# A change to a kernel

A Trainium2 kernel in raw Bass. Each change is traced through the code before it is run; then its result is given, and at the end why.

## The inputs

The reference program's inputs, by name, type and shape:

~~~text
x: float32 [3125, 256]
src: int32 [50000]
dst: int32 [50000]
edge_attr_2: float32 [50000, 2]
L0_gnn_W1: float32 [256, 128]
L0_gnn_b1: float32 [128]
L0_gnn_W2: float32 [128, 256]
L0_gnn_b2: float32 [256]
L1_gnn_W_forward: float32 [64, 256]
L1_gnn_W_reverse: float32 [64, 256]
L1_gnn_attn_forward: float32 [1, 4, 64]
L2_gnn_W0: float32 [256, 256]
L2_gnn_al0: float32 [4, 64]
L2_gnn_ar0: float32 [4, 64]
L2_gnn_W1: float32 [256, 256]
L2_gnn_al1: float32 [4, 64]
L2_gnn_ar1: float32 [4, 64]
L2_gnn_W2: float32 [256, 256]
L2_gnn_al2: float32 [4, 64]
L2_gnn_ar2: float32 [4, 64]
L3_gnn_W: float32 [256, 256]
L3_gnn_att_src: float32 [4, 64]
L3_gnn_att_dst: float32 [4, 64]
L3_gnn_bias: float32 [256]
~~~

## The kernel

This version passes the check below. Parts that the changes do not touch are left out, as marked.

~~~python
from contextlib import ExitStack
import concourse.bass as bass
from concourse import mybir
from concourse.alu_op_type import AluOpType as ALU
ACT = mybir.ActivationFunctionType
AX = mybir.AxisListType
F32 = mybir.dt.float32
F16 = mybir.dt.float16
BF16 = mybir.dt.bfloat16
I32 = mybir.dt.int32
U32 = mybir.dt.uint32
RMAX = bass.bass_isa.ReduceOp.max
P = 128
N = 3125
E = 50000
NB = -(-N // P)
NP = NB * P
T = 392
GT = 14
G = T // GT
SLOTS = 4
RING = GT // 2
TC = T // 4
PAD_ROWS = -(-P * T // NP)
TAB = (NP + PAD_ROWS) * NP
ZD = 8
ZW = TAB // P // ZD
H = 4
D = 64
# ... lines 30 to 34 left out
    def __init__(self, sem, n=0):
        self.sem, self.n = sem, n
# ... lines 37 to 45 left out
class Scope:
# ... lines 47 to 59 left out
    def sb(self, name, shape, dt):
        return self.ctx.enter_context(self.nc.sbuf_tensor(f"{self.tag}_{name}", shape, dt))
    def ps(self, name, shape, dt=F32):
        return self.ctx.enter_context(self.nc.psum_tensor(f"{self.tag}_{name}", shape, dt))
    def sem(self, name):
        self.sems.append(self.nc.alloc_semaphore(f"{self.tag}_{name}"))
        return self.sems[-1]
    def pool_dma_sem(self, name):
        return self.nc.alloc_semaphore(f"{self.tag}_{name}")
# ... lines 69 to 74 left out
LG = 16
NLG = 26
TILES = LG * NLG
# ... lines 78 to 81 left out
PLANE = [0, 0, 1, 2, 2, 2, 3, 3, 3]
class Records:
    def __init__(self, nc, ctx):
        self.dram = nc.dram_tensor("records", (P * TILES, 4), F32).ap()
        self.by_matmul = nc.dram_tensor("records_by_matmul", (P, 4 * TILES), F32).ap()
        self.rec = ctx.enter_context(nc.sbuf_tensor("rec", [P, T, 4], F32))
        self.place = ctx.enter_context(nc.sbuf_tensor("place", [P, T], U32))
        self.tile_block = ctx.enter_context(nc.sbuf_tensor("tile_block", [P, TILES], I32))
# ... lines 90 to 92 left out
def scatter_records(pool, records, n):
    for t in range(records.next, min(records.next + n, SCATTERED)):
        pool.indirect_dma_start(out=records.dram, out_offset=bass.IndirectOffsetOnAxis(records.place[:, t:t + 1], 0),
                                in_=records.rec[:, t, :], in_offset=None).then_inc(records.scattered, 16)
    records.next = min(records.next + n, SCATTERED)
NG = 5
BG = NB // NG
def normalise(nc, tag, x, h, records=None):
    with ExitStack() as ctx:
        s = Scope(nc, ctx, tag)
        stats = s.sb("stats", [P, NB, 6], F32)
        mv = s.sb("mv", [P, NB, 2], F32)
        sd = s.sb("sd", [P, NB], F32)
        rstd = s.sb("rstd", [P, NB], F32)
        shift = s.sb("shift", [P, NB], F32)
        eps = s.sb("eps", [P, 1], F32)
        eps_set, stats_ready, mv_ready = s.sem("eps_set"), s.sem("stats_ready"), s.sem("mv_ready")
        sd_ready, rstd_ready, shift_ready, h_done = (s.sem(n) for n in ("sd_ready", "rstd_ready", "shift_ready", "h_done"))
# ... lines 111 to 118 left out
        def _(dve):
            dve.memset(eps[:], 1e-5).then_inc(eps_set, 1)
            for g in range(NG + 1):
                if g < NG:
                    for b in range(g * BG, (g + 1) * BG):
                        dve.bn_stats(stats[:, b, :], x[:, b, :]).then_inc(stats_ready, 1)
                    dve.wait_ge(stats_ready, (g + 1) * BG)
                    for b in range(g * BG, (g + 1) * BG):
                        dve.bn_aggr(mv[:, b, :], stats[:, b, :]).then_inc(mv_ready, 1)
                if g >= 1:
                    at = group(g - 1)
                    dve.wait_ge(sd_ready, g)
                    dve.reciprocal(rstd[:, at], sd[:, at]).then_inc(rstd_ready, 1)
                    dve.wait_ge(rstd_ready, g)
                    dve.scalar_tensor_tensor(shift[:, at], mv[:, at, 0], -1.0, rstd[:, at], ALU.mult, ALU.mult).then_inc(shift_ready, 1)
        @block.scalar
        def _(act):
            act.wait_ge(eps_set, 1)
            for g in range(NG + 1):
                if g < NG:
                    act.wait_ge(mv_ready, (g + 1) * BG)
                    act.activation(sd[:, group(g)], mv[:, group(g), 1], ACT.Sqrt, bias=eps[:, 0:1]).then_inc(sd_ready, 1)
                if g >= 1:
                    act.wait_ge(shift_ready, g)
                    for b in range((g - 1) * BG, g * BG):
                        act.activation(h[:, b, :], x[:, b, :], ACT.Relu, bias=shift[:, b:b + 1],
                                       scale=rstd[:, b:b + 1]).then_inc(h_done, 1)
            act.wait_ge(h_done, NB)
UN = 4
def project(nc, tag, h, kk, weights, width, out, ident, stacked=None, loaded=None, shared=None,
            added=False, biased=None, records=None):
    full = width + (2 * H if shared is not None else 0)
    with ExitStack() as ctx:
# ... lines 152 to 156 left out
        turned = s.sb("turned", [P, UN, kk * P], F32)
# ... lines 158 to 162 left out
        turn_ready, turn_copied, made, taken = (s.sem(n) for n in (
# ... lines 164 to 176 left out
        def _(pool):
            if biased:
                pool.wait_ge(bias_in, 16)
                for g in range(NG):
                    rows = biased[0][:, g * BG:(g + 1) * BG, :]
                    pool.tensor_tensor(rows, rows, bias_all[:].to_broadcast([P, BG, 256]), ALU.add).then_inc(bias_added, 1)
                pool.wait_ge(bias_added, NG)
# ... lines 184 to 186 left out
        def _(pe):
            if stacked:
                pe.wait_ge(w_in, 48)
                for k in range(kk):
                    last = pe.transpose(ps_o[:, 0, k * P:(k + 1) * P], raw[:, k * P:(k + 1) * P], ident[:])
                last.then_inc(w_turned, 1)
            for n in range(NB + 2):
                if n < NB:
                    if n >= UN:
                        pe.wait_ge(turn_copied, n - UN + 1)
                    for k in range(kk):
                        last = pe.transpose(ps_t[:, n % UN, k * P:(k + 1) * P], h[:, n, k * P:(k + 1) * P], ident[:])
                    last.then_inc(turn_ready, 1)
# ... lines 200 to 204 left out
                if n >= 2:
                    b = n - 2
                    pe.wait_ge(turn_copied, b + 1)
                    if b >= UN:
                        pe.wait_ge(taken, b - UN + 1)
                    for k in range(kk):
                        last = pe.matmul(ps_o[:, b % UN, 0:full], turned[:, b % UN, k * P:(k + 1) * P], w[:, k, :],
                                         start=(k == 0), stop=(k == kk - 1))
                    last.then_inc(made, 1)
        @block.scalar
        def _(act):
            for n in range(NB):
                act.wait_ge(turn_ready, n + 1)
                if n >= UN:
                    act.wait_ge(made, n - UN + 1)
                act.copy(turned[:, n % UN, :], ps_t[:, n % UN, 0:kk * P]).then_inc(turn_copied, 1)
        @block.vector
        def _(dve):
            if stacked:
# ... lines 224 to 227 left out
                for k in range(2):
                    dve.tensor_tensor(products[:, k].rearrange("p c (h d) -> p c h d", h=H),
                                      w[:, :, k * D:(k + 1) * D].rearrange("p c (o d) -> p c o d", o=1).to_broadcast(by_head),
                                      vectors[:, 0, :].rearrange("p (o h d) -> p o h d", o=1, h=H).to_broadcast(by_head),
                                      ALU.mult).then_inc(w_multiplied, 1)
# ... lines 233 to 237 left out
            for n in range(NB):
                dve.wait_ge(made, n + 1)
                if added:
                    dve.wait_ge(bias_added, n // BG + 1)
                    dve.tensor_tensor(out[:, n, 0:full], out[:, n, 0:full], ps_o[:, n % UN, 0:full], ALU.add).then_inc(taken, 1)
                else:
                    dve.tensor_copy(out[:, n, 0:full], ps_o[:, n % UN, 0:full]).then_inc(taken, 1)
            dve.wait_ge(taken, NB)
def adjacency(nc, src, dst, attr, table, table_zero, zeros, room, room2, key_rows, ident, dinv, records, nodes, nodes_loaded):
    with ExitStack() as ctx:
# ... lines 248 to 254 left out
        after = s.sb("after", [P, P], BF16)
# ... lines 256 to 269 left out
        nothing = s.sb("nothing", [P, TILES], BF16)
# ... lines 271 to 274 left out
        ps_deg = s.ps("ps_deg", [P, 512])
        ps_c = s.ps("ps_c", [P, 2, 512])
        ps = [ps_c[:, u % 2, u // 2 * 64:u // 2 * 64 + 2 * GT] for u in range(SLOTS)]
        ps_s = s.ps("ps_s", [P, 4, 512])
        ps_t = ps_s[:, 0, :].rearrange("p (c q) -> p c q", c=4)
        ps_r = ps_s[:, 1:3, :]
        at = s.sb("at", [P, T, 2], F32)
        empty = s.sb("empty", [P, TILES], F32)
        of_block = room[:].rearrange("p b f -> p (b f)").bitcast(F16)[:, 0:NB * T].rearrange("p (b t) -> p b t", b=NB)
        upto = zeros[:, 0:NB * T]
        some = s.sb("some", [P, BG, T], F32)
        partial = s.sb("partial", [P, T], F32)
        place_f = s.sb("place_f", [P, T], F32)
        place_i, slot, tile = (room[:].rearrange("p b f -> p (b f)").bitcast(I32)[:, NB * 256 - (k + 1) * T:NB * 256 - k * T] for k in range(3))
        held = s.sb("held", [P, NB], F16)
        held_f = s.sb("held_f", [P, NB], F32)
        total_i = s.sb("total_i", [P, NB], I32)
        tiles = s.sb("tiles", [P, NB], F32)
        before = s.sb("before", [P, NB], F32)
        ends_t = s.sb("ends_t", [NB, 1], F32)
        tile_i = s.sb("tile_i", [P, TILES], I32)
# ... lines 296 to 302 stand in the diff
        number16 = s.sb("number16", [P, P], F16)
        tile16 = s.sb("tile16", [P, TILES], F16)
        room16, zeros16 = room[:].rearrange("p b f -> p (b f)").bitcast(BF16), zeros[:].bitcast(BF16)
        ONE = SORT * VALUES * P
# ... lines 307 to 309 left out
        ordered = room[:].rearrange("p b f -> p (b f)")[:, 0:4 * TILES]
        spot_ready, tile_ready, weighted_ready, sort_used, ordered_ready, ordered_out = (s.sem(n) for n in (
            "spot_ready", "tile_ready", "weighted_ready", "sort_used", "ordered_ready", "ordered_out"))
        attr_in, empty_set, empty_out, step_s, held_ready, held_summed, ends_ready, ends_turned, beyond_ready, beyond_summed, ranked = (
            s.sem(n) for n in ("attr_in", "empty_set", "empty_out", "step", "held_ready", "held_summed", "ends_ready", "ends_turned",
# ... lines 315 to 320 stand in the diff
                 "edges_in", "keys_ready", "keys_turned", "keys_copied", "keys_out", "consts_set", "pair_set", "same_ready",
                 "same_used", "own_ready", "counted", "picked", "cells_ready", "values_ready", "cells_free", "row_free",
                 "pool_pass", "act_pass", "sp_pass", "pe_pass"))
        numbers_set, places_set, away_ready, hot_p_ready, hot_b_ready, hot_used, rooted, dinv_ready = (
# ... lines 325 to 329 left out
        def _(sync):
            sync.dma_start(src_i[:], src).then_inc(edges_in, 16)
            sync.dma_start(dst_i[:], dst).then_inc(edges_in, 16)
            sync.dma_start(at[:], attr.rearrange("p (t c) -> p t c", c=2)).then_inc(attr_in, 16)
# ... lines 334 to 349 left out
        def _(pool):
            pool.memset(ident[:], 0.0).then_inc(ident_set, 1)
            pool.wait_ge(ident_set, 1)
            pool.affine_select(out=ident[:], in_=ident[:], compare_op=ALU.not_equal, fill=1.0, base=0,
# ... lines 354 to 362 left out
            pool.wait_ge(table_zero, ZD * 16)
            def group(n, u):
# ... lines 365 to 368 left out
                for k in range(GT):
                    pool.indirect_dma_start(out=table.rearrange("(w o) -> w o", o=1),
# ... lines 371 to 382 left out
            for n in range(PLAIN_TURNS * SLOTS, G):
                group(n, n % SLOTS)
                scatter_records(pool, records, 2)
                landed(n)
        @block.tensor
        def _(pe):
# ... lines 389 to 391 left out
            pe.wait_ge(ident_set, 2)
            for c in range(4):
                last = pe.transpose(ps_t[0:TC, c, :], key[:, c * TC:(c + 1) * TC], ident[:])
            last.then_inc(keys_turned, 1)
# ... lines 396 to 401 stand in the diff
                pe.matmul(ps_r[:, 1, 0:NB], every[:], held[:], start=True, stop=True).then_inc(held_summed, 1)
                pe.wait_ge(ends_ready, 1)
                pe.transpose(ps_r[0:NB, 0, 0:P], records.ends[:], ident[:]).then_inc(ends_turned, 1)
                pe.wait_ge(beyond_ready, 1)
                pe.matmul(ps_r[:, 1, 0:TILES], every[0:NB, :], beyond[:], start=True, stop=True).then_inc(beyond_summed, 1)
            equal, earlier = pair[:, 1:3], pair[:, 2:4]
            def sort_some(u, lo, hi):
                for a in range(lo, min(hi, SORT * VALUES)):
                    k, c = divmod(a, VALUES)
                    last = pe.matmul(ps_s[:, PLANE[c], 0:TILES], weighted[u % 2][:, k, c, :], tile_hot[u % 2][:, k, :], start=False, stop=True,
                                     skip_group_check=True)
                    if a == SORT * VALUES - 1:
                        last.then_inc(sort_used, 1)
# ... lines 415 to 419 left out
            def turn(i, sorting=False):
                for u in range(SLOTS):
# ... lines 422 to 426 left out
                    for half in range(2):
                        for r in range(RING):
# ... lines 429 to 431 left out
                            for k in range(j, GT):
                                last = pe.matmul(ps[u][:, 2 * k:2 * k + 2], same[:, r * GT + k, :], equal,
                                                 start=(j == 0 and k == 0), stop=False, skip_group_check=True)
                            last.then_inc(same_used, 1)
# ... lines 436 to 439 left out
                        for r in range(RING):
                            k = half * RING + r
                            last = pe.matmul(ps[u][:, 2 * k:2 * k + 2], own[:, half, r, :], earlier, start=False,
                                             stop=(half == 1), skip_group_check=True)
                    last.then_inc(counted, 1)
# ... lines 445 to 448 left out
                    for k in range(GT):
                        last = pe.matmul(ps_deg[:, 0:NB], hot_p[:, u % 2, k, :], hot_b[:, u % 2, k, :], start=False, stop=True,
                                         skip_group_check=True)
                    last.then_inc(hot_used, 1)
# ... lines 453 to 457 left out
            for plane in range(4):
                pe.matmul(ps_s[:, plane, 0:TILES], nothing[:, 0:P], nothing[:], start=True, stop=True, skip_group_check=True)
            with pe.Fori(2, CELL_TURNS) as i:
                turn(i, sorting=True)
            sort_operands(G - 8 + 1)
# ... lines 463 to 476 stand in the diff
            def weigh(v, m, t):
                act.wait_ge(spot_ready, m)
                act.sem_inc(act_pass, 1)
                act.wait_ge(sort_used, m)
                act.sem_inc(act_pass, 1)
                for k in range(SORT):
                    for c in range(VALUES):
                        last = act.activation(weighted[v][:, k, c, :], spot_hot[v][:, k, :], ACT.Copy, scale=values[:, c, bass.ds(t + k, 1)])
                last.then_inc(weighted_ready, 1)
            def turn(i, sorting=False):
                for u in range(SLOTS):
# ... lines 488 to 490 left out
                    for k in range(GT):
                        last = act.activation(away[:, u % 2, k, :], number[:], ACT.Abs, bias=minus_p[:, bass.ds(n * GT + k, 1)])
                    last.then_inc(away_ready, 1)
                    act.wait_ge(away_ready, n + 1)
                    act.sem_inc(act_pass, 1)
                    act.activation(hot_p[:, u % 2], away[:, u % 2], ACT.Relu, bias=one[:, 0:1], scale=-1.0).then_inc(hot_p_ready, 1)
                    act.wait_ge(cells_ready, i * SLOTS + u + 1)
                    act.sem_inc(act_pass, 1)
                    act.copy(value[:, u, :], ps[u][:, 0:2 * GT:2]).then_inc(values_ready, 1)
# ... lines 500 to 503 left out
            weigh(0, 1, 0)
            with act.Fori(2, CELL_TURNS) as i:
                turn(i, sorting=True)
            act.wait_ge(hot_used, 2 + G)
# ... lines 508 to 515 stand in the diff
            dve.memset(pair[:], 1.0).then_inc(pair_set, 1)
            dve.wait_ge(pair_set, 1)
            dve.memset(pair[:, 2:3], 0.0).then_inc(pair_set, 1)
            dve.wait_ge(edges_in, 32)
            dve.scalar_tensor_tensor(out=key[:], in0=src_i[:], scalar=float(NP), in1=dst_i[:], op0=ALU.mult,
# ... lines 521 to 532 left out
            dve.tensor_scalar(minus_p[:], p_i[:], -1.0, None, ALU.mult).then_inc(places_set, 1)
            dve.wait_ge(places_set, 2)
            dve.tensor_tensor(node_b[:], dst_i[:], minus_p[:], ALU.add).then_inc(places_set, 1)
            dve.wait_ge(places_set, 3)
            dve.wait_ge(numbers_set, 6)
            dve.tensor_scalar(node_b[:], node_b[:], 1.0 / P, None, ALU.mult).then_inc(places_set, 1)
# ... lines 539 to 544 stand in the diff
            dve.sem_inc(own_ready, 1)
            def cells(n, u):
                ts = bass.ds(n * GT, GT)
                dve.wait_ge(counted, 1 + n + 1)
                dve.wait_ge(cells_free, n + 1)
                dve.scalar_tensor_tensor(pick[:, u, :], onward[:, u, :], -1.0, ps[u][:, 1:2 * GT:2], ALU.add, ALU.is_gt).then_inc(picked, 1)
                dve.wait_ge(picked, n * 2 + 1)
                dve.tensor_tensor(pick[:, u, :], pick[:, u, :], spare[:, ts], ALU.mult).then_inc(picked, 1)
# ... lines 553 to 558 left out
            def sort_blocks():
                dve.wait_ge(attr_in, 16)
                step.add(dve.tensor_copy(records.rec[:, :, 0].bitcast(I32), src_i[:]))
                step.add(dve.tensor_copy(records.rec[:, :, 2:4], at[:]))
                link(dve.tensor_scalar(place_f[:], dst_i[:], float(N), -256.0, ALU.is_ge, ALU.mult))
# ... lines 564 to 569 left out
                dve.wait_ge(table_zero, ZD * 16)
                for b in range(NB):
                    step.add(dve.tensor_tensor_scan(upto[:, b * T:(b + 1) * T], ones[:, 0:1].to_broadcast([P, T]), of_block[:, b, :], 0.0,
                                                    ALU.mult, ALU.add))
                dve.wait_ge(step.sem, step.n)
            def rank():
# ... lines 576 to 579 left out
                link(dve.tensor_tensor_scan(records.ends[:], ones[:, 0:1].to_broadcast([P, NB]), tiles[:], 0.0, ALU.mult, ALU.add))
                link(dve.tensor_copy(before[:], ps_r[:, 0, 0:NB]))
                link(dve.tensor_tensor(tiles[:], records.ends[:], tiles[:], ALU.subtract))
                link(dve.scalar_tensor_tensor(before[:], tiles[:], float(P), before[:], ALU.mult, ALU.add))
# ... lines 584 to 589 left out
                for g in range(NG):
                    for k in range(BG):
                        b = g * BG + k
                        step.add(dve.scalar_tensor_tensor(some[:, k, :], counts[:, b, :], before[:, b:b + 1], of_block[:, b, :], ALU.add, ALU.mult))
                    dve.wait_ge(step.sem, step.n)
                    link(dve.tensor_reduce((place_f if g == 0 else partial)[:], some[:].rearrange("p b t -> p t b"), AX.X, ALU.add))
# ... lines 596 to 600 left out
                link(dve.scalar_tensor_tensor(records.place[:], slot, float(TILES), tile, ALU.mult, ALU.add))
                late = slice(SCATTERED, T)
# ... lines 603 to 608 left out
                for c in range(2):
                    first, second, third = (values[:, 3 + 3 * c + k, :] for k in range(3))
                    link(dve.tensor_copy(part16[:], at[:, late, c]))
                    link(dve.tensor_copy(first, part16[:]))
                    link(dve.tensor_tensor(third, at[:, late, c], first, ALU.subtract))
# ... lines 614 to 618 left out
            def hot_of(v, m, t):
                dve.wait_ge(sort_used, m)
                for k in range(SORT):
                    last = dve.tensor_scalar(spot_hot[v][:, k, :], number16[:], spot[:, bass.ds(t + k, 1)], None, ALU.is_equal)
                last.then_inc(spot_ready, 1)
                for k in range(SORT):
                    last = dve.tensor_scalar(tile_hot[v][:, k, :], tile16[:], tile_f[:, bass.ds(t + k, 1)], None, ALU.is_equal)
                last.then_inc(tile_ready, 1)
            def turn(i, sorting=False):
                for u in range(SLOTS):
                    n = i * SLOTS + u
                    dve.wait_ge(row_in[u], i * 16 + 16)
                    for half in range(2):
# ... lines 632 to 643 left out
                        dve.tensor_tensor(own[:, half], diagonal, after[:].rearrange("p (o q) -> p o q", o=1).to_broadcast([P, RING, P]),
                                          ALU.mult).then_inc(own_ready, 1)
# ... lines 646 to 659 left out
                turn(i, sorting=True)
            dve.wait_ge(sort_used, 2 + G - 8 + 1)
            dve.tensor_copy(ordered.rearrange("p (c j) -> p c j", c=4), ps_s[:, :, 0:TILES]).then_inc(ordered_ready, 1)
            dve.wait_ge(ordered_ready, 1)
# ... lines 664 to 670 stand in the diff
CBLK = CW // P
TURN = CS * CBLK
TURNS = NB // TURN
def gcn_pass(nc, tag, table, rhs, width, emit, per, scratch, records):
    assert TURNS * TURN + 1 == NB
    with ExitStack() as ctx:
        s = Scope(nc, ctx, tag)
        cols = s.sb("cols", [P, CS, NB, CW], F16)
        ps = s.ps("ps", [P, TURN, 512])
        chunk_in = [s.sem(f"chunk_in{u}") for u in range(CS)]
        chunk_free, sp_pass = s.sem("chunk_free"), s.sem("sp_pass")
        summed, bank_free, pe_pass, dve_step = s.sem("summed"), s.sem("bank_free"), s.sem("pe_pass"), s.sem("dve_step")
        tensors = scratch(s)
        block = ctx.enter_context(nc.Block())
# ... lines 685 to 691 stand in the diff
                for u in range(CS):
                    sync.wait_ge(chunk_free, i * CS + u + 1)
                    sync.sem_inc(sp_pass, 1)
                    sync.dma_start(cols[:, u], tab[:, :, bass.ds((i * CS + u) * CW, CW)]).then_inc(chunk_in[u], 16)
# ... lines 696 to 698 left out
        def _(pe):
            pe.sem_inc(chunk_free, CS)
            def one(u, j, bank):
                for b in range(NB):
                    last = pe.matmul(ps[:, bank, 0:width], cols[:, u, b, j * P:(j + 1) * P], rhs[:, b, :],
                                     start=(b == 0), stop=(b == NB - 1))
                last.then_inc(summed, 1)
# ... lines 706 to 719 left out
        def _(dve):
            dve.sem_inc(bank_free, TURN)
            step = Count(dve_step)
            with dve.Fori(0, TURNS) as i:
                step.enter(i, TURN * per)
                for bank in range(TURN):
                    dve.wait_ge(summed, i * TURN + bank + 1)
                    emit(dve, bass.ds(i * TURN + bank, 1), ps[:, bank, :], step, tensors)
# ... lines 728 to 730 left out
            emit(dve, slice(NB - 1, NB), ps[:, 0, :], step, tensors)
def split_scaled(nc, feats, width, dinv, scaled, parts, records):
    with ExitStack() as ctx:
# ... lines 734 to 737 left out
        groups = [slice(g * BG, (g + 1) * BG) for g in range(NG)]
        @block.gpsimd
        def _(pool):
            scatter_records(pool, records, 8)
        @block.vector
        def _(dve):
            for b in groups:
                dve.tensor_tensor(scaled[:, b, :], feats[:, b, :], spread(dinv[:, b], BG, width), ALU.mult).then_inc(step, 1)
# ... lines 746 to 751 left out
            dve.wait_ge(step, 3 * NG)
        @block.scalar
        def _(act):
            for g, b in enumerate(groups):
                act.wait_ge(step, g + 1)
                act.copy(parts[:, b, 0:width], scaled[:, b, :]).then_inc(hi_done, 1)
            for g, b in enumerate(groups):
                act.wait_ge(step, NG + g + 1)
                act.copy(parts[:, b, width:2 * width], rest[:, b, :]).then_inc(mid_done, 1)
def gcn_layers(nc, table, feats, width, dinv, bias, records):
    with ExitStack() as ctx:
# ... lines 763 to 769 left out
        with nc.Block() as block:
            @block.sync
            def _(sync):
                sync.dma_start(bias_all[:], bias.rearrange("(a n) -> a n", a=1).to_broadcast([P, width])).then_inc(bias_in, 16)
# ... lines 774 to 803 left out
BANKS = 6
# ... lines 805 to 820 left out
def edge_layer(nc, records, node_rows, ident, x):
    with ExitStack() as ctx:
# ... lines 823 to 854 left out
        ps = s.ps("ps", [P, BANKS, 512])
# ... lines 856 to 881 left out
        def _(pe):
            def sum_of(j):
# ... lines 884 to 890 left out
                pe.matmul(ps[:, j % BANKS, 0:MW], hot[:, g % 2, k, :], value[:, g % 2, k, :], start=True, stop=True).then_inc(summed, 1)
            def turn(g):
                pe.wait_ge(top_ready, g + 1)
                pe.transpose(ps_m[0:H, 0, 0:P], top[:], ident[:]).then_inc(turned, 1)
# ... lines 895 to 909 left out
        def _(act):
            act.wait_ge(hot_const, 3)
            def hot_of(g):
                if g >= 2:
                    act.wait_ge(summed, (g - 1) * LG)
                for k in range(LG):
                    j = g * LG + k
                    last = act.activation(away[:, g % 2, k, :], number[:], ACT.Abs, bias=away_from[:, j:j + 1])
                last.then_inc(away_ready, 1)
                act.wait_ge(away_ready, g + 1)
                act.activation(hot[:, g % 2], away[:, g % 2], ACT.Relu, bias=one[:, 0:1], scale=-1.0).then_inc(hot_ready, 1)
            def reverse_of(g):
# ... lines 922 to 925 left out
                for k in range(LG):
                    j = g * LG + k
                    last = act.activation(tmp[:, v, k, :], row[:, u, k, D:2 * D], ACT.Copy, scale=rec[:, j, 3:4])
                last.then_inc(reverse_ready, 1)
# ... lines 930 to 947 left out
        def _(dve):
# ... lines 949 to 968 left out
            dve.tensor_scalar(away_from[:], rec[:, :, 1], -1.0, None, ALU.mult).then_inc(hot_const, 1)
# ... lines 970 to 1024 left out
            def blocks_of(g):
                _, at = nc.values_load_multi_w_load_instructions(records.tile_block[0:1, g * LG:(g + 1) * LG],
# ... lines 1027 to 1039 left out
            for g in range(NLG):
                at = blocks_of(g - 1) if g >= 1 else None
# ... lines 1042 to 1056 left out
            at = blocks_of(NLG - 1)
# ... lines 1058 to 1087 left out
def attention_messages(nc, a, x, h, ident, records):
    node_rows = nc.dram_tensor("node_rows", (NP, F1), F32).ap()
    normalise(nc, "n1", x, h, records)
    with ExitStack() as ctx:
        rows = ctx.enter_context(nc.sbuf_tensor("l1_rows", [P, NB, F1], F32))
# ... lines 1093 to 1096 left out
HW = 3 * DW
# ... lines 1098 to 1101 left out
GB = max(WIDTHS)
# ... lines 1103 to 1113 left out
STEEP = 2.0 ** 60
assert FIRST[CHUNKS] == NB and sum(SIZES) == NB and (H * NU) % MASKS == 0
assert set(WIDTHS[:WIDE]) == {WIDTHS[0]} and set(WIDTHS[WIDE:]) == {WIDTHS[WIDE]}
def gat_terms(nc, tag, h, weights, att_src, att_dst, t, parts, er_rows, columns, ident, x=None, bias=None):
    full = 256 + 2 * H
    with ExitStack() as ctx:
        s = Scope(nc, ctx, tag)
        turned = s.sb("turned", [P, NB, 256], F32)
# ... lines 1122 to 1171 left out
        def _(pe):
            for m in range(len(PAIRS) + BEHIND):
                if m < len(PAIRS):
                    if m >= 3:
                        pe.wait_ge(turn_copied, m - 2)
                    for b in PAIRS[m]:
                        for k in range(2):
                            at = m % 3 * 512 + b % 2 * 256 + k * P
                            last = pe.transpose(ps_o[:, 1, at:at + P], h[:, b, k * P:(k + 1) * P], ident[:])
                    last.then_inc(turn_ready, 1)
                if m >= BEHIND:
# ... lines 1183 to 1185 left out
                    for b in PAIRS[m - BEHIND]:
                        for k in range(2):
                            last = pe.matmul(ps_e[:, b * 2 * H:(b + 1) * 2 * H], turned[:, b, k * P:(k + 1) * P], w[:, k, 256:full],
                                             start=(k == 0), stop=(k == 1))
            last.then_inc(terms_made, 1)
            for b in range(NB):
                if b >= 10 and b % 5 == 0:
                    pe.wait_ge(scaled, 2 * (b // 5 - 1))
                for k in range(2):
                    last = pe.matmul(ps_o[:, b // 5 % 2, b % 5 * 256:(b % 5 + 1) * 256], turned[:, b, k * P:(k + 1) * P], w[:, k, 0:256], start=(k == 0), stop=(k == 1))
# ... lines 1196 to 1201 left out
        def _(act):
            for m, pair in enumerate(PAIRS):
                act.wait_ge(turn_ready, m + 1)
                act.activation(turned[:, pair[0]:pair[-1] + 1, :].rearrange("p b f -> p (b f)"),
                               ps_o[:, 1, m % 3 * 512:m % 3 * 512 + 256 * len(pair)], ACT.Relu).then_inc(turn_copied, 1)
            act.wait_ge(step_s, CEN)
            act.activation(u[:], cen[:], ACT.Exp).then_inc(exps, 1)
            act.activation(u2[:], cen[:], ACT.Exp, scale=0.2).then_inc(exps, 1)
# ... lines 1210 to 1212 left out
            for n in range(11):
                if n < 10:
                    act.wait_ge(scaled, n + 1)
                    act.wait_ge(column_set, n + 1)
                    act.copy(part(n, 0), whole[:, n % 3]).then_inc(hi_done, 1)
                if n >= 1:
                    act.wait_ge(rest_done, n)
                    act.copy(part(n - 1, 1), whole[:, (n - 1) % 3]).then_inc(mid_done, 1)
# ... lines 1221 to 1224 left out
        def _(dve):
# ... lines 1226 to 1232 left out
            for v in range(2):
                dve.tensor_tensor(products[:, v], w[:, :, 0:256], vectors[:, v:v + 1, :].to_broadcast([P, 2, 256]), ALU.mult).then_inc(w_multiplied, 1)
# ... lines 1235 to 1238 left out
            if x is not None:
                dve.wait_ge(bias_in, 16)
                for g in range(NG):
                    rows = x[:, g * BG:(g + 1) * BG, :]
                    dve.tensor_tensor(rows, rows, bias_all[:].to_broadcast([P, BG, 256]), ALU.add).then_inc(bias_added, 1)
# ... lines 1244 to 1249 left out
            dve.tensor_scalar(ext[:, 4:8], ext[:, 8:12], -1.0, None, ALU.mult).then_inc(ext_ready, 1)
# ... lines 1251 to 1267 left out
            def column(n):
# ... lines 1269 to 1274 left out
                dve.tensor_tensor(whole[:, n % 3, :, :, 0:D].rearrange("p b h d -> p (b h) d"),
                                  ps_o[:, g % 2, 0:5 * 256].rearrange("p (n d) -> p n d", d=D),
                                  spread(weight[:, 5 * g:5 * g + 5, :].rearrange("p b h -> p (b h)"), 5 * H, D), ALU.mult).then_inc(scaled, 1)
# ... lines 1278 to 1296 left out
            if x is not None:
                dve.wait_ge(bias_added, NG)
# ... lines 1299 to 1315 left out
def attend(nc, tag, columns, t, parts, h, ident, residual, loops=None, last_x=None):
    with ExitStack() as ctx:
# ... lines 1318 to 1326 left out
        ps = s.ps("ps", [P, 2 * GB, 512])
# ... lines 1328 to 1343 left out
        def _(pe):
            pe.sem_inc(masks_free, MASKS)
            for n in range(ITEMS):
                k, nblk = n % H, WIDTHS[n // H]
                pe.wait_ge(evacuated, n + 1)
                for q, (b0, nb) in enumerate(UNITS):
                    slot = (n * NU + q) % MASKS
                    pe.wait_ge(masks_ready, n * NU + q + 1)
                    for b in range(b0, b0 + nb):
                        for j in range(nblk):
# ... lines 1354 to 1356 left out
                            last = pe.matmul(bank[:, HW:2 * HW], side[:, slot, b - b0, j * P:(j + 1) * P], parts[:, b, 1, k, :],
                                             start=False, stop=(b == NB - 1), skip_group_check=True)
                    last.then_inc(masks_free, 1)
        @block.scalar
        def _(act):
            def evacuate(n):
# ... lines 1363 to 1365 left out
                act.copy(taken[:, n % 2, 0:nblk, :], ps[:, GB * (n % 2):GB * (n % 2) + nblk, 0:2 * HW]).then_inc(evacuated, 1)
            act.sem_inc(evacuated, 2)
            for n in range(ITEMS):
                k, width = n % H, WIDTHS[n // H] * P
                act.wait_ge(er_in[n % 2], (n // 2 + 1) * 16)
                for q, (b0, nb) in enumerate(UNITS):
                    slot = (n * NU + q) % MASKS
                    act.wait_ge(masks_free, n * NU + q + 1)
                    for b in range(b0, b0 + nb):
                        last = act.activation(side[:, slot, b - b0, 0:width], er[:, n % 2, 0:width], ACT.Sigmoid,
                                              bias=t["elb"][:, b, k:k + 1], scale=STEEP)
                    last.then_inc(side_ready, 1)
# ... lines 1378 to 1381 left out
        def _(dve):
# ... lines 1383 to 1398 left out
            def scale(n):
                rows, at, k, nblk = places(n)
                dve.wait_ge(step.sem, step.n)
                step.add(dve.tensor_tensor(third(n, 0), third(n, 0), spread(t["vs"][:, k, rows, :].rearrange("p b s -> p (b s)"), 2 * nblk, DW), ALU.mult))
            def both(n):
                rows, at, k, nblk = places(n)
# ... lines 1405 to 1407 left out
            def invert(n):
                rows, at, k, nblk = places(n)
# ... lines 1410 to 1413 left out
            def divide(n):
                rows, at, k, nblk = places(n)
                dve.wait_ge(step.sem, step.n)
                step.add(dve.tensor_tensor(total[:, 0:nblk, 0:D], total[:, 0:nblk, 0:D], spread(rden[:, 0:nblk], nblk, D), ALU.mult))
            def add(n):
                rows, at, k, nblk = places(n)
# ... lines 1420 to 1424 left out
                else:
                    step.add(dve.scalar_tensor_tensor(last_x[:, rows, at], total[:, 0:nblk, 0:D], 0.0, last_x[:, rows, at], ALU.max, ALU.add))
            def positive(n, q):
# ... lines 1428 to 1440 left out
                dve.tensor_tensor(pos[:, slot, 0:nb, 0:width], cols[:, b0:b0 + nb, 0:width], side[:, slot, 0:nb, 0:width], ALU.mult).then_inc(pos_ready, 1)
# ... lines 1442 to 1448 left out
            if loops is not None:
                own.add(dve.tensor_copy(eye[:], ident[:]))
                dve.wait_ge(own.sem, own.n)
            for u in range(ITEMS * NU):
                n, q = divmod(u, NU)
                positive(n, q)
                if n >= 1:
                    {4: add_middle, 5: add_low, 6: scale}.get(q, lambda n: None)(n - 1)
# ... lines 1457 to 1461 left out
            for part in (add_middle, add_low, scale, both, invert, divide, add):
                part(ITEMS - 1)
            dve.wait_ge(step.sem, step.n)
def gat_layer(nc, tag, table, er_rows, h, ident, weights, att_src, att_dst, residual, x=None, bias=None, last_x=None):
    with ExitStack() as ctx:
# ... lines 1467 to 1471 left out
        columns = Columns(s, table, er_rows)
        gat_terms(nc, tag + "t", h, weights, att_src, att_dst, t, parts, er_rows, columns, ident, x, bias)
        attend(nc, tag + "a", columns, t, parts, h, ident, residual, x, last_x)
def program(nc, a, out):
    cells = nc.dram_tensor("table", (TAB,), F16).ap()
    table = cells[0:NP * NP].rearrange("(s d) -> s d", d=NP)
    key_rows = nc.dram_tensor("key_rows", (T, P), F32).ap()
    er_rows = nc.dram_tensor("er_rows", (NB * H, P), F32).ap()
    with ExitStack() as ctx:
        x = ctx.enter_context(nc.sbuf_tensor("x", [P, NB, 256], F32))
        h = ctx.enter_context(nc.sbuf_tensor("h", [P, NB, 256], F32))
        ident = ctx.enter_context(nc.sbuf_tensor("ident", [P, P], F32))
        c_rec = ctx.enter_context(ExitStack())
        records = Records(nc, c_rec)
        with ExitStack() as c0:
            dinv = c0.enter_context(nc.sbuf_tensor("dinv", [P, NB], F32))
            f1 = c0.enter_context(nc.sbuf_tensor("f1", [P, NB, 128], F32))
            with ExitStack() as c1:
                zeros = c1.enter_context(nc.sbuf_tensor("zeros", [P, ZW + ZW % 2], F16))
                w1 = c1.enter_context(nc.sbuf_tensor("w1", [P, 2, 128], F32))
                table_zero = nc.alloc_semaphore("table_zero")
# ... lines 1493 to 1500 stand in the diff
        c_rec.close()
        normalise(nc, "n2", x, h)
        for n in range(3):
            gat_layer(nc, f"g{n}", table, er_rows, h, ident, a[f"L2_gnn_W{n}"], a[f"L2_gnn_al{n}"], a[f"L2_gnn_ar{n}"], n < 2,
                      last_x=x if n == 2 else None)
        normalise(nc, "n3", x, h)
        gat_layer(nc, "g3", table, er_rows, h, ident, a["L3_gnn_W"], a["L3_gnn_att_src"], a["L3_gnn_att_dst"], False, x, a["L3_gnn_bias"])
# ... lines 1508 to 1519 left out
def kernel(**inputs):
# ... lines 1521 to 1528 left out
    arrays["edge_attr_2"] = np.concatenate([arrays["edge_attr_2"], np.zeros((P * T - E, 2), arrays["edge_attr_2"].dtype)]).reshape(P, 2 * T)
# ... lines 1530 to 1534 left out
~~~

## The check

Each version is built for the chip and then run in the instruction-level simulator with its race detector on. The run must end, and the outputs must be finite and agree with the reference within bounds. A version can fail by a data race, a semaphore race, a deadlock, NaN or inf, wrong values, a read of memory that it has not written, or a refusal by the build. The simulator fills memory that was never written with NaN and refuses most reads of bytes that still belong to an earlier tile. The race detector takes semaphore waits and drains, with what follows from them, as order. Queue order serves between TensorE's matmuls and transposes, except in the row-tile case below; on another engine it does not order a compute instruction's write after an earlier compute instruction's read, whatever the distance. It also counts as data races, when nothing orders them, two engines on one PSUM bank and 32-partition quadrant, reads included; two matmuls from different row tiles of one tiling mode into one bank and quadrant; and two Pool instructions in which different Q7 cores both read or both write the same 16 partitions, the cores being counted from each operand's start partition. A wait on an engine's compute instruction covers its earlier compute instructions. Most reads of SBUF or PSUM bytes last written under another tensor's name are refused, padding included.

## Change 1, to the kernel above

~~~diff
--- before.py
+++ after.py
@@ -296,7 +296,7 @@
         beyond = s.sb("beyond", [NB, TILES], BF16)
         every = s.sb("every", [P, P], BF16)
         ones = s.sb("ones", [P, 1], F16)
-        numbers = room2[:].rearrange("p b f -> p (b f)")
+        numbers = some[:].rearrange("p b t -> p (b t)")
         values = numbers[:, 0:VALUES * SORTED].rearrange("p (c t) -> p c t", c=VALUES)
         spot, tile_f = (numbers[:, (VALUES + k) * SORTED:(VALUES + k + 1) * SORTED] for k in range(2))
         part16 = s.sb("part16", [P, SORTED], BF16)
@@ -315,6 +315,16 @@
                                "beyond_ready", "beyond_summed", "ranked"))
         zeros_set, x_padded, ident_set = s.sem("zeros_set"), s.sem("x_padded"), s.sem("ident_set")
         x, x_in, w1, w1_in = nodes
+        stats = s.sb("stats", [P, NB, 6], F32)
+        mv = s.sb("mv", [P, NB, 2], F32)
+        sd, rstd, shift = (s.sb(n, [P, NB], F32) for n in ("sd", "rstd", "shift"))
+        eps = s.sb("eps", [P, 1], F32)
+        turned = some[:].rearrange("p b t -> p (b t)")[:, 0:UN * 256].rearrange("p (u f) -> p u f", u=UN)
+        node_t = [ps_s[:, 1 + u, 0:256] for u in range(2)]
+        ps_n = s.ps("ps_n", [P, 512])
+        node_o = [ps_s[:, 3, 0:P], ps_n[:, 0:P]]
+        eps_set, stats_ready, mv_ready, sd_ready, rstd_ready, shift_ready, h_done, turn_ready, turn_copied, made, made_taken = (s.sem(n) for n in (
+            "eps_set", "stats_ready", "mv_ready", "sd_ready", "rstd_ready", "shift_ready", "h_done", "turn_ready", "turn_copied", "made", "made_taken"))
         (edges_in, keys_ready, keys_turned, keys_copied, keys_out, consts_set, pair_set, same_ready, same_used, own_ready,
          counted, picked, cells_ready, values_ready, cells_free, row_free, pool_pass, act_pass, sp_pass, pe_pass) = (
              s.sem(n) for n in (
@@ -396,6 +406,24 @@
             pe.sem_inc(hot_used, 2)
             pe.wait_ge(numbers_set, 6)
             pe.matmul(ps_deg[:, 0:NB], nothing[:, 0:P], nothing[:, 0:NB], start=True, stop=False, skip_group_check=True)
+            pe.wait_ge(nodes_loaded, 48)
+            for n in range(NB + 2):
+                if n < NB:
+                    pe.wait_ge(h_done, n + 1)
+                    if n >= 2:
+                        pe.wait_ge(turn_copied, n - 1)
+                    for k in range(2):
+                        last = pe.transpose(node_t[n % 2][:, k * P:(k + 1) * P], room[:, n, k * P:(k + 1) * P], ident[:])
+                    last.then_inc(turn_ready, 1)
+                if n >= 2:
+                    b = n - 2
+                    pe.wait_ge(turn_copied, b + 1)
+                    if b >= 2:
+                        pe.wait_ge(made_taken, b - 1)
+                    for k in range(2):
+                        last = pe.matmul(node_o[b % 2], turned[:, b % UN, k * P:(k + 1) * P], w1[:, k, :], start=(k == 0), stop=(k == 1),
+                                         skip_group_check=True)
+                    last.then_inc(made, 1)
             def rank_sums():
                 pe.wait_ge(held_ready, 1)
                 pe.matmul(ps_r[:, 0, 0:NB], after[:], held[:], start=True, stop=True)
@@ -463,14 +491,31 @@
             sort_some(0, 0, SORT * VALUES)
         @block.scalar
         def _(act):
-            act.wait_ge(zeros_set, 1)
-            for q in range(ZD):
-                act.dma_start(table.rearrange("(q p w) -> q p w", q=ZD, p=P)[q], zeros[:, 0:ZW]).then_inc(table_zero, 16)
             full = (NB - 1) * P
             act.dma_start(x[:, 0:NB - 1, :], rows_of(x_in[0:full, :])).then_inc(nodes_loaded, 16)
             act.wait_ge(x_padded, 1)
             act.dma_start(x[0:N - full, NB - 1, :], x_in[full:N, :]).then_inc(nodes_loaded, 16)
             act.dma_start(w1[:], w1_in.rearrange("(k p) n -> p k n", p=P)).then_inc(nodes_loaded, 16)
+            act.wait_ge(zeros_set, 1)
+            for q in range(ZD):
+                act.dma_start(table.rearrange("(q p w) -> q p w", q=ZD, p=P)[q], zeros[:, 0:ZW]).then_inc(table_zero, 16)
+            act.wait_ge(eps_set, 1)
+            for g in range(NG):
+                act.wait_ge(mv_ready, (g + 1) * BG)
+                act.activation(sd[:, g * BG:(g + 1) * BG], mv[:, g * BG:(g + 1) * BG, 1], ACT.Sqrt, bias=eps[:, 0:1]).then_inc(sd_ready, 1)
+            def turn_out(b):
+                act.wait_ge(turn_ready, b + 1)
+                if b >= UN:
+                    act.wait_ge(made, b - UN + 1)
+                act.copy(turned[:, b % UN, :], node_t[b % 2]).then_inc(turn_copied, 1)
+            for b in range(NB):
+                if b % BG == 0:
+                    act.wait_ge(shift_ready, b // BG + 1)
+                act.activation(room[:, b, :], x[:, b, :], ACT.Relu, bias=shift[:, b:b + 1], scale=rstd[:, b:b + 1]).then_inc(h_done, 1)
+                if b >= 2:
+                    turn_out(b - 2)
+            for b in range(NB - 2, NB):
+                turn_out(b)
             act.sem_inc(values_ready, SLOTS)
             act.wait_ge(numbers_set, 6)
             act.wait_ge(places_set, 3)
@@ -508,8 +553,9 @@
             act.activation(root[:], ps_deg[:, 0:NB], ACT.Sqrt, bias=one[:, 0:1]).then_inc(rooted, 1)
         @block.vector
         def _(dve):
+            dve.memset(x[:, NB - 1, :], 0.0).then_inc(x_padded, 1)
             dve.memset(zeros[:].bitcast(U32), 0).then_inc(zeros_set, 1)
-            dve.memset(x[:, NB - 1, :], 0.0).then_inc(x_padded, 1)
+            dve.memset(eps[:], 1e-5).then_inc(eps_set, 1)
             dve.memset(empty[:], 0.0).then_inc(empty_set, 1)
             dve.wait_ge(empty_set, 1)
             dve.memset(empty[:].rearrange("p (j c) -> p j c", c=4)[:, :, 1], -1.0).then_inc(empty_set, 1)
@@ -539,6 +585,26 @@
             dve.wait_ge(places_set, 4)
             dve.wait_ge(keys_turned, 1)
             dve.tensor_copy(key_t[:], ps_t[0:TC, :, :]).then_inc(keys_copied, 1)
+            def first_nodes():
+                dve.wait_ge(nodes_loaded, 48)
+                for g in range(NG + 1):
+                    if g < NG:
+                        for b in range(g * BG, (g + 1) * BG):
+                            dve.bn_stats(stats[:, b, :], x[:, b, :]).then_inc(stats_ready, 1)
+                        dve.wait_ge(stats_ready, (g + 1) * BG)
+                        for b in range(g * BG, (g + 1) * BG):
+                            dve.bn_aggr(mv[:, b, :], stats[:, b, :]).then_inc(mv_ready, 1)
+                    if g >= 1:
+                        at = slice((g - 1) * BG, g * BG)
+                        dve.wait_ge(sd_ready, g)
+                        dve.reciprocal(rstd[:, at], sd[:, at]).then_inc(rstd_ready, 1)
+                        dve.wait_ge(rstd_ready, g)
+                        dve.scalar_tensor_tensor(shift[:, at], mv[:, at, 0], -1.0, rstd[:, at], ALU.mult, ALU.mult).then_inc(shift_ready, 1)
+                for b in range(NB):
+                    dve.wait_ge(made, b + 1)
+                    dve.tensor_copy(room2[:, b, :], node_o[b % 2]).then_inc(made_taken, 1)
+                dve.wait_ge(made_taken, NB)
+            first_nodes()
             dve.wait_ge(keys_ready, 2)
             dve.wait_ge(pair_set, 2)
             dve.sem_inc(row_free, SLOTS)
@@ -664,7 +730,6 @@
             dve.wait_ge(rooted, 1)
             dve.reciprocal(dinv[:], root[:]).then_inc(dinv_ready, 1)
             dve.wait_ge(dinv_ready, 1)
-            dve.wait_ge(nodes_loaded, 48)
 PLAIN_TURNS = 2
 CW = 256
 CS = 4
@@ -685,7 +750,7 @@
         tab = table.rearrange("(b p) d -> p b d", p=P)
         @block.gpsimd
         def _(pool):
-            scatter_records(pool, records, 88)
+            scatter_records(pool, records, 98)
         @block.sync
         def _(sync):
             with sync.Fori(0, TURNS) as i:
@@ -1493,8 +1558,6 @@
                 nodes_loaded = nc.alloc_semaphore("nodes_loaded")
                 adjacency(nc, a["src"], a["dst"], a["edge_attr_2"], cells, table_zero, zeros, h, f1, key_rows, ident, dinv, records,
                           (x, a["x"], w1, a["L0_gnn_W1"]), nodes_loaded)
-                normalise(nc, "n0", x, h, records)
-                project(nc, "p0", h, 2, None, 128, f1, ident, None, w1, records=records)
             gcn_layers(nc, table, f1, 128, dinv, a["L0_gnn_b1"], records)
             project(nc, "p1", f1, 1, a["L0_gnn_W2"], 256, x, ident, added=True, biased=(x, a["L0_gnn_b2"]), records=records)
         attention_messages(nc, a, x, h, ident, records)
~~~

### Trace

1. Hunks in order.
 - `numbers` moves from `room2` (f1) to `some`, and with it `values`, `spot`, `tile_f`.
 - New small SBUF tensors: `stats`, `mv`, `sd`, `rstd`, `shift`, `eps`. `turned` is a view of `some`; `node_t` lies in ps_s banks 1 and 2, `node_o` in ps_s bank 3 and the new `ps_n`; eleven semaphores are added.
 - PE gets the node transposes and matmuls before `rank_sums`.
 - ACT issues the x loads before the table zeroing, then does Sqrt, Relu into `room` and the copies into `turned`.
 - DVE zeroes the x pad first, sets `eps`, and runs `first_nodes` after the `key_t` copy. Its final `nodes_loaded` wait goes.
 - `gcn_pass` scatters 98 instead of 88. `normalise` n0 and `project` p0 are removed.

2. PSUM space. `ps_deg` takes one bank, `ps_c` two, `ps_s` four and `ps_n` one. The Trainium skill gives eight 2 KiB banks per partition, so the printed sum is exactly eight. Lines 271 to 274 are left out; nothing printed shows a ninth bank. SBUF grows by 600 + 200 + 300 + 4 bytes, before padding; the total cannot be formed.

3. Does `numbers` fit in `some`? `some` has 5 * 392 = 1960 fp32 words. `PLANE` has nine entries, so VALUES is 9 and `numbers` needs 11 * SORTED. The sort runs G - 8 + 1 = 21 batches of SORT. Since `ONE = SORT * VALUES * P` and `zeros` holds 3216 * 3200 / 128 / 8 = 10050 two-byte elements, a buffer of ONE there allows SORT of at most 8, as 9 gives 10368. Then SORTED is at most 168 and `numbers` takes at most 1848 words. It fits on that inference; the exact constants are left out.

4. Lifetimes within `some`: `turned` first, then the rank products, then `numbers`. PE's last read of `turned` is matmul 24, which brings `made` to 25. DVE waits `made` 25 inside `first_nodes` before it can reach rank's writes. In rank the last read is the `tensor_reduce` under `link`. `values` is written with the index `late`, which is defined after `records.place`, so after that reduction. All views share one tensor name. The printed order keeps the three uses apart; the exact writes of `spot` are left out.

5. Loads. DVE: `dve.memset(x[:, NB - 1, :], 0.0).then_inc(x_padded, 1)`. ACT waits it before the tail DMA. Three DMAs raise `nodes_loaded` to 48, and DVE and PE both wait for the full 48, so no intermediate count is trusted, as the Trainium skill warns in its DMA page on the sixteen increments. ACT has no wait on `nodes_loaded` itself, yet it reads x in Relu. Is that ordered? It waits `shift_ready`, which DVE raises after its own wait for 48, so the order follows. The removed wait at DVE's end is covered by the earlier ones.

6. Statistics, by hand. g=0: `bn_stats` 0..4, wait `stats_ready` 5, `bn_aggr`, `mv_ready` 5. g=1: blocks 5..9 to `mv_ready` 10, then wait `sd_ready` 1. ACT has `eps_set` and issues the Sqrt at `mv_ready` 5. At g=4 DVE reaches `mv_ready` 25 and waits `sd_ready` 4, which ACT gives from `mv_ready` 20. At g=5 it waits `sd_ready` 5. ACT runs all five Sqrts before any Relu, and DVE needs nothing from Relu until `made`. `rstd` is waited before `shift` reads it, and ACT's `shift_ready` covers both.

7. Pipeline, first trips. ACT does Relu 0, 1, 2, then `turn_out(0)` waiting `turn_ready` 1. PE transposes 0 after `h_done` 1 and 1 after `h_done` 2. At n=2 it needs `turn_copied` 1, which `turn_out(0)` gives without needing PE further. Then PE does matmul 0.
 Middle: ACT at b=10 calls `turn_out(8)`, waiting `turn_ready` 9 and `made` 5. Matmul 4 stands at n=6, after `h_done` 7, `turn_copied` 5 and `made_taken` 3. ACT has passed these h and copy counts, and DVE takes in order.
 Last: `turn_out(23)` and `turn_out(24)` need `made` 20 and 21, at n=21 and 22; these need `turn_copied` 21 at most. PE at n=26 waits `turn_copied` 25 and `made_taken` 23. DVE ends with 25. No cycle appears.

8. PSUM reuse. `node_t[n % 2]` is rewritten after `turn_copied` n-1, which is the copy of n-2. `node_o[b % 2]` is rewritten after `made_taken` b-1, the take of b-2. While ACT reads bank 1, PE can write bank 2, bank 3 or `ps_n`; DVE's two banks alternate likewise. DVE's earlier `ps_t` read is in bank 0, which the node code never writes. Every `start` clears only its own bank, and the transposes here do not accumulate.

9. Handover to later users. `rank_sums` writes banks 1 and 2 after `held_ready`. ACT's reads there ended at `turn_copied` 25, which PE has waited for. Bank 3 was last read by DVE at block 24; the plane-clearing matmuls come after DVE's later signals, by way of `held_ready`. `ps_n` has no later use here.

10. `turned[b % 4]` is rewritten after `made` b-3, meaning matmul b-4 is done. `room` blocks are written once each by ACT, read after `h_done`; PE's reads end before `made` 25. `of_block` and the place buffers in `room` are used by sort and rank code. DVE reaches these after `first_nodes`. Could another engine write `room` sooner? Lines 564 to 569 are left out; the printed lines show none.

11. Does f1 survive? DVE writes all 25 blocks of `room2`, and `numbers` was its only printed user. Other uses in the left-out lines 307 to 309 cannot be seen. h is overwritten later, but its normalised content is already consumed. x is not altered, so `p1` adds onto the original.

12. DVE's entry. Before `first_nodes` it waits `edges_in`, `numbers_set` 6, `places_set` 4 and `keys_turned` 1. PE gives `keys_turned` before its node loop. ACT is in its node code before its own `numbers_set` wait, and no printed DVE wait before `first_nodes` needs later ACT work. `row_free` comes later, only delaying sync.

13. Scatter count. n0 and p0 took `records`, so their share is gone; two passes at +10 would restore 20. The amounts in the left-out lines and the number of passes cannot be seen. `scatter_records` caps at SCATTERED, so an excess is harmless; a shortfall would matter only to a later total.

14. Operand rules. ACT and DVE read PSUM, PE writes it, and Pool touches none of it. `w1` is [P, 2, 128] and matches `node_o`. `at` in `first_nodes` is local, so it does not hide the attribute tensor.

15. No fault is found in the printed lines. The riskiest access is `turned` and `numbers` inside `some`, closed by `dve.wait_ge(made, b + 1)` before rank. Next come a left-out use of `room2` and the scatter total. The forecast is a pass.

Verdict before the run: it passes the check (chance of passing: 80 in 100).

### Result

The version passed the check.

## Why change 1 passed

A near version failed with a data race:

~~~text
PsumBankConflict: PSUM bank conflict (core 0): DVE READ(adj_ps_s) and the earlier PE WRITE(adj_ps_s) both use PSUM bank 6, partitions 0-31, and nothing orders them: the earlier instruction is PE instruction #21 and engine DVE is only synchronized with PE instructions through #13.
Prior Instruction I-1481 :  PE Matmult out=[dt.float32@adj_ps_s_set+1792:[[2048, 128], [1, 128]]] in=[dt.float32@w1_set+128:[[256, 128], [1, 128]], dt.float32@adj_some_set+640:[[1960, 128], [1, 128]]] start_tensor_calc=False stop_tensor_calc=True tile_size=(128, 128) tile_position=(0, 0)  update:S[adj_made]++1
[cut]
~~~

From that version to this one:

~~~diff
--- before.py
+++ after.py
@@ -322,5 +322,6 @@
         turned = some[:].rearrange("p b t -> p (b t)")[:, 0:UN * 256].rearrange("p (u f) -> p u f", u=UN)
         node_t = [ps_s[:, 1 + u, 0:256] for u in range(2)]
-        node_o = [ps_s[:, 3, u * P:(u + 1) * P] for u in range(UN)]
+        ps_n = s.ps("ps_n", [P, 512])
+        node_o = [ps_s[:, 3, 0:P], ps_n[:, 0:P]]
         eps_set, stats_ready, mv_ready, sd_ready, rstd_ready, shift_ready, h_done, turn_ready, turn_copied, made, made_taken = (s.sem(n) for n in (
             "eps_set", "stats_ready", "mv_ready", "sd_ready", "rstd_ready", "shift_ready", "h_done", "turn_ready", "turn_copied", "made", "made_taken"))
@@ -418,8 +419,8 @@
                     b = n - 2
                     pe.wait_ge(turn_copied, b + 1)
-                    if b >= UN:
-                        pe.wait_ge(made_taken, b - UN + 1)
+                    if b >= 2:
+                        pe.wait_ge(made_taken, b - 1)
                     for k in range(2):
-                        last = pe.matmul(node_o[b % UN], turned[:, b % UN, k * P:(k + 1) * P], w1[:, k, :], start=(k == 0), stop=(k == 1),
+                        last = pe.matmul(node_o[b % 2], turned[:, b % UN, k * P:(k + 1) * P], w1[:, k, :], start=(k == 0), stop=(k == 1),
                                          skip_group_check=True)
                     last.then_inc(made, 1)
@@ -602,5 +603,5 @@
                 for b in range(NB):
                     dve.wait_ge(made, b + 1)
-                    dve.tensor_copy(room2[:, b, :], node_o[b % UN]).then_inc(made_taken, 1)
+                    dve.tensor_copy(room2[:, b, :], node_o[b % 2]).then_inc(made_taken, 1)
                 dve.wait_ge(made_taken, NB)
             first_nodes()
~~~

The easiest place to break is the hand-over of PSUM output banks from PE to DVE. `node_o = [ps_s[:, 3, 0:P], ps_n[:, 0:P]]` gives neighbouring blocks different banks, and `if b >= 2:` with `pe.wait_ge(made_taken, b - 1)` holds PE until DVE has taken block b-2. At b=2 PE waits `made_taken` 1, the take of block 0, before it writes bank 3 of `ps_s` again. At b=1 it writes `ps_n` while DVE may read `ps_s`.

The near version put four outputs side by side in that one bank and waited only from `b >= UN`. In the message, +1792 is 3 * 512 + 2 * 128, and `adj_some_set+640` is 2 * 256 + 128. The write is therefore the second matmul of slot 2, likely block 2. Counting the printed PE transposes and matmuls from 1, block 2 ends at #21 and block 0 at #13, so the DVE read is likely the copy of block 0. Different columns do not help. The check's rule, and the Trainium skill's PSUM page, count bank and 32-partition quadrant.

The new bank also fits: 1 + 2 + 4 + 1 printed banks make eight.

On a chip. No chip run of this version is shown, and a pass in the simulator leaves that open.

The trace in hindsight. The forecast was right. Step 8 decided it: `made_taken` b-1 is the take of b-2, and DVE's two banks alternate, which is exactly what the near version lacked. Step 15 ranked the views inside `some` as riskier, although the near run points to the output banks. 

Steps 3, 4, 9, 10, 11, 12 and 13 leaned partly on left-out lines; SORT as at most 8 and SORTED as at most 168 in step 3 are inferences. The pass settles that the space fits and, for the simulator only, that `numbers` within `some` is sound, that no left-out use of `room2` or `room` breaks the run, and that the scatter total causes no failure. The exact constants stay unknown.

To carry over. When PE output is pipelined to another engine through PSUM, count slots by bank and quadrant, not by columns: check that each matmul's wait covers the last read of any slot in its bank.
